# Sparsemax cross-attention with a residual cosine and sine feed-forward layer

A Trainium2 kernel in Tile, and a series of changes to it. Each change is traced through the code, then its result is given.

The kernel treats each of 8 batches as two groups of row tiles: half 0 has six 128-row tiles, half 1 has a leftover tile and six more. For each group `fill_tile` puts scaled score gaps into one of three `scores` buffers, `newton` rounds solve for the row threshold `u`, and `finish` turns the gaps into weights, transposes them and multiplies them with the values. A step `s` finishes group `s - 2`, updates groups `s - 1` and `s`, fills group `s + 1`, and works through `prep` and `tail` pieces; `run` merges these lists by fractional position. Groups `s - 2` and `s + 1` share a buffer, and `zip_longest` places each finishing piece in front of the filling piece of the same index. Tile draws the semaphores from the order in which the code emits reads and writes, and pools with fixed slot counts bound how many tiles are live.

## The inputs

The reference program's inputs, by name, type and shape:

~~~text
x: float32 [8, 100, 512]
ctx_1024: float32 [8, 722, 512]
L0_xattn_Wq: float32 [512, 512]
L0_xattn_bq: float32 [512]
L0_xattn_Wk: float32 [512, 512]
L0_xattn_bk: float32 [512]
L0_xattn_Wv: float32 [512, 512]
L0_xattn_bv: float32 [512]
L0_xattn_Wo: float32 [512, 512]
L0_xattn_bo: float32 [512]
L0_ffn_theta: float32 [512, 512]
L0_ffn_phi: float32 [512, 512]
L0_ffn_theta_noise: float32 [512, 512]
L0_ffn_phi_noise: float32 [512, 512]
~~~

## The kernel

This version passes the check below.

~~~python
import math
from contextlib import ExitStack
from itertools import zip_longest
import concourse.bass as bass
import concourse.tile as tile
from concourse import mybir
from concourse.bass import ds
from concourse.masks import make_identity
from concourse._compat import with_exitstack
FP = mybir.dt.float32
I32 = mybir.dt.int32
BF = mybir.dt.bfloat16
U8 = mybir.dt.uint8
AF = mybir.ActivationFunctionType
ALU = mybir.AluOpType
AX = mybir.AxisListType
PSUM = bass.MemoryType.PSUM
B, Q, S, DM = 8, 100, 722, 512
H, HD = 16, 32
P = 128
NG = DM // P
HG = P // HD
NR = HG * Q
NFULL = NR // P
LEFT = NR - NFULL * P
NT = NG * NFULL + 1
SH = S // 2
CK = 121
NC = 6
SP = CK * NC
GT = NFULL * 2 + 1
SCALE = HD ** -0.5
EPS = 1e-5
N_NEWTON = 5
N_NEWTON_ALL = 20
RESIDUAL = 4e-6
TWO_PI = 2.0 * math.pi
INV_2PI = 1.0 / TWO_PI
C1 = 6.28125
C2 = 1.93500518798828125e-3
C3 = TWO_PI - C1 - C2
MAGIC = 1.5 * 2.0 ** 23
@with_exitstack
def xattn_ffn(
    ctx: ExitStack,
    tc: tile.TileContext,
    x: bass.AP,
    ctxT: bass.AP,
    wq: bass.AP,
    bq: bass.AP,
    wk: bass.AP,
    bk: bass.AP,
    wv: bass.AP,
    bv: bass.AP,
    wo: bass.AP,
    bo: bass.AP,
    theta: bass.AP,
    phi: bass.AP,
    theta_noise: bass.AP,
    phi_noise: bass.AP,
    out: bass.AP,
):
    nc = tc.nc
    const = ctx.enter_context(tc.tile_pool(name="const", bufs=1))
    big = ctx.enter_context(tc.tile_pool(name="big", bufs=1))
    vpool = ctx.enter_context(tc.tile_pool(name="vpool", bufs=3))
    rows = ctx.enter_context(tc.tile_pool(name="rows", bufs=1))
    work = ctx.enter_context(tc.tile_pool(name="work", bufs=2))
    small = ctx.enter_context(tc.tile_pool(name="small", bufs=4))
    ps_sc = ctx.enter_context(tc.tile_pool(name="ps_sc", bufs=2, space=PSUM))
    ps_tr = ctx.enter_context(tc.tile_pool(name="ps_tr", bufs=1, space=PSUM))
    ps_m = ctx.enter_context(tc.tile_pool(name="ps_m", bufs=2, space=PSUM))
    ident = const.tile([P, P], FP, name="ident")
    make_identity(nc, ident)
    eps_t = const.tile([P, 1], FP, name="eps_t")
    nc.vector.memset(eps_t, EPS)
    half_pi = const.tile([P, 1], FP, name="half_pi")
    nc.vector.memset(half_pi, math.pi / 2)
    zero_b = const.tile([P, 1], FP, name="zero_b")
    nc.vector.memset(zero_b, 0.0)
    seg = const.tile([P, GT, 8], FP, name="seg")
    nc.vector.memset(seg, 1.0)
    nc.vector.memset(seg[:, :, 0:1], 0.0)
    inv_j = const.tile([P, GT, 8], FP, name="inv_j")
    for j in range(8):
        nc.vector.memset(inv_j[:, :, j : j + 1], 1.0 / (j + 1))
    resid = const.tile([P, B, NT], FP, name="resid")
    def load_w(w, name):
        t = const.tile([P, NG, DM], FP, name=name)
        nc.sync.dma_start(t, w.rearrange("(c p) f -> p c f", p=P))
        return t
    def load_bias_T(b, name):
        t = const.tile([P, NG], FP, name=name)
        nc.sync.dma_start(t, b)
        return t
    def load_bias_row(b, name):
        t = const.tile([P, DM], FP, name=name)
        nc.sync.dma_start(t, b.partition_broadcast(P))
        return t
    x_tiles = {}
    def load_x(b):
        x_t = rows.tile([Q, DM], FP, name="x_t", bufs=3)
        nc.sync.dma_start(x_t, x[ds(b, 1)].rearrange("o q d -> q (o d)"))
        return x_t
    def load_ctx(b):
        c_t = big.tile([P, NG, S], FP, name="c_t")
        nc.sync.dma_start(c_t, ctxT[ds(b, 1)].rearrange("o (c p) s -> p (o c) s", p=P))
        return c_t
    x_first = load_x(0)
    wq_sb = load_w(wq, "wq_sb")
    bq_sb = load_bias_T(bq, "bq_sb")
    c_first = load_ctx(0)
    wk_sb = load_w(wk, "wk_sb")
    bk_sb = load_bias_T(bk, "bk_sb")
    wv_sb = load_w(wv, "wv_sb")
    bv_sb = load_bias_row(bv, "bv_sb")
    bo_sb = load_bias_row(bo, "bo_sb")
    cos_sb = load_w(theta, "cos_sb")
    sin_sb = load_w(phi, "sin_sb")
    wo_sb = load_w(wo, "wo_sb")
    qb = [const.tile([P, 2, NR + HD - LEFT], FP, name=f"qb{i}") for i in range(2)]
    for t in qb:
        nc.gpsimd.memset(t, 0.0)
    scores = [const.tile([P, GT, SP], FP, name=f"scores{i}") for i in range(3)]
    for t in scores:
        nc.gpsimd.memset(t[:, :, S:], 0.0)
    def phases(w_sb, noise, quarter, bias_t, lo, hi):
        nv = noise.rearrange("(c p) f -> p c f", p=P)
        for c in range(NG):
            a = w_sb[:, c, :]
            n_t = rows.tile([P, DM], FP, name="n_t", tag="sq", bufs=2)
            nc.sync.dma_start(n_t, nv[:, c, :])
            nc.gpsimd.tensor_tensor(a, a, n_t, ALU.add)
            nc.gpsimd.tensor_scalar(n_t, a, INV_2PI, quarter, ALU.mult, ALU.add)
            nc.gpsimd.tensor_scalar(n_t, n_t, MAGIC, 1.0, ALU.add, ALU.mult)
            nc.gpsimd.tensor_scalar(n_t, n_t, -MAGIC, -1.0, ALU.add, ALU.mult)
            for part in (C1, C2, C3):
                m_t = rows.tile([P, DM], FP, name="m_t", tag="sq", bufs=2)
                nc.gpsimd.tensor_scalar(m_t, n_t, part, 1.0, ALU.mult, ALU.mult)
                nc.gpsimd.tensor_tensor(a, a, m_t, ALU.add)
            nc.gpsimd.tensor_scalar(a, a, hi, lo, ALU.min, ALU.max)
        for c in range(NG):
            nc.scalar.activation(w_sb[:, c, :], w_sb[:, c, :], AF.Sin, bias=bias_t)
    def layernorm(x_t):
        st = small.tile([Q, 6], FP, name="st")
        nc.vector.bn_stats(st, x_t)
        mv = small.tile([Q, 2], FP, name="mv")
        nc.vector.bn_aggr(mv, st)
        sd = small.tile([Q, 1], FP, name="sd")
        nc.scalar.activation(sd, mv[:, 1:2], AF.Sqrt, bias=eps_t[:Q])
        rs = small.tile([Q, 1], FP, name="rs")
        nc.vector.reciprocal(rs, sd)
        h_t = rows.tile([Q, DM], FP, name="h_t")
        nc.vector.tensor_scalar(h_t, x_t, mv[:, 0:1], rs, ALU.subtract, ALU.mult)
        pt = ps_m.tile([P, NG, P], FP, name="pm")
        for c in range(NG):
            nc.tensor.transpose(pt[:, c, :Q], h_t[:, c * P : (c + 1) * P], ident[:Q, :Q])
        hT = work.tile([P, NG, Q], FP, name="hT")
        nc.scalar.copy(hT, pt[:, :, :Q])
        return hT
    def loads(b, st):
        st["x"] = load_x(b)
        st["c"] = load_ctx(b)
    def norm(st):
        st["hT"] = layernorm(st["x"])
        nc.gpsimd.tensor_tensor(st["x"], st["x"], bo_sb[:Q], ALU.add)
    def queries(st, half):
        pq = ps_m.tile([P, NG, P], FP, name="pm")
        for k in range(2):
            g = 2 * half + k
            for c in range(NG):
                nc.tensor.matmul(
                    pq[:, k, :Q],
                    lhsT=wq_sb[:, c, g * P : (g + 1) * P],
                    rhs=st["hT"][:, c, :],
                    start=(c == 0),
                    stop=(c == NG - 1),
                )
        for j in range(HG):
            r = slice(j * HD, (j + 1) * HD)
            nc.vector.tensor_tensor(
                qb[half][r, :, j * Q : (j + 1) * Q],
                pq[r, :2, :Q],
                bq_sb[r, 2 * half : 2 * half + 2, None].to_broadcast([HD, 2, Q]),
                ALU.add,
            )
    def keys(st, g):
        if g % 2 == 0:
            st["k", g // 2] = big.tile([P, 2, S], FP, name=f"k_t{g // 2}")
        pk = ps_sc.tile([P, 2, 512], FP, name="psc")
        for i in range(2):
            for c in range(NG):
                nc.tensor.matmul(
                    pk[:, i, :SH],
                    lhsT=wk_sb[:, c, g * P : (g + 1) * P],
                    rhs=st["c"][:, c, i * SH : (i + 1) * SH],
                    start=(c == 0),
                    stop=(c == NG - 1),
                )
        nc.scalar.activation(
            st["k", g // 2][:, g % 2, :].rearrange("p (i s) -> p i s", i=2),
            pk[:, :, :SH],
            AF.Identity,
            bias=bk_sb[:, g : g + 1],
        )
    def values(st, c):
        if c == 0:
            st["v"] = vpool.tile([P, NC, DM], FP, name="v_t")
        n = min(CK, S - c * CK)
        pv = ps_m.tile([P, DM], FP, name="pm")
        for k in range(NG):
            nc.tensor.matmul(
                pv[:n],
                lhsT=st["c"][:, k, c * CK : c * CK + n],
                rhs=wv_sb[:, k, :],
                start=(k == 0),
                stop=(k == NG - 1),
            )
        nc.vector.tensor_tensor(st["v"][:n, c, :], pv[:n], bv_sb[:n], ALU.add)
    def prep(b, st, half):
        ks = [lambda g=g: keys(st, g) for g in (2 * half, 2 * half + 1)]
        if half == 0:
            return [lambda: norm(st), lambda: queries(st, 0), *ks]
        return [lambda: queries(st, 1), *ks] + [lambda c=c: values(st, c) for c in range(NC)]
    def tiles_of(half):
        t = [(g, c) for g in (2 * half, 2 * half + 1) for c in range(NFULL)]
        return [(None, NFULL), *t] if half else t
    def fill_tile(st, gr, i):
        g, c = gr["tiles"][i]
        psc = ps_sc.tile([P, 2, 512], FP, name="psc")
        for k in range(2):
            if g is not None:
                nc.tensor.matmul(
                    psc[:, k, :SH],
                    lhsT=qb[g // 2][:, g % 2, c * P : (c + 1) * P],
                    rhs=st["k", g // 2][:, g % 2, k * SH : (k + 1) * SH],
                    start=True,
                    stop=True,
                )
            else:
                for gg in range(NG):
                    nc.tensor.matmul(
                        psc[gg * HD : (gg + 1) * HD, k, :SH],
                        lhsT=qb[gg // 2][:, gg % 2, NFULL * P :],
                        rhs=st["k", gg // 2][:, gg % 2, k * SH : (k + 1) * SH],
                        start=True,
                        stop=True,
                    )
        top = gr["top"]
        nc.vector.max(top[:, i, :], psc[:, :, :SH])
        m_t = small.tile([P, 1], FP, name="m1")
        nc.vector.tensor_scalar(m_t, top[:, i, 0:1], SCALE, None, ALU.mult)
        nc.scalar.activation(
            gr["y"][:, i, :S].rearrange("p (k s) -> p k s", k=2),
            psc[:, :, :SH],
            AF.Identity,
            bias=m_t,
            scale=-SCALE,
        )
    def new_group(half, buf):
        return {
            "tiles": tiles_of(half),
            "y": scores[buf],
            "top": small.tile([P, GT, 8], FP, name="top", bufs=2),
        }
    def start_group(gr):
        n = len(gr["tiles"])
        top = gr["top"]
        y8 = small.tile([P, GT, 8], FP, name="y8", bufs=1)
        nc.vector.tensor_tensor(
            y8[:, :n], top[:, :n, 0:1].to_broadcast([P, n, 8]), top[:, :n], ALU.subtract
        )
        cs = small.tile([P, GT, 8], FP, name="cs", bufs=2)
        nc.vector.tensor_tensor_scan(
            cs[:, :n].rearrange("p t j -> p (t j)"),
            seg[:, :n].rearrange("p t j -> p (t j)"),
            y8[:, :n].rearrange("p t j -> p (t j)"),
            0.0,
            ALU.mult,
            ALU.add,
        )
        nc.vector.tensor_scalar(cs[:, :n], cs[:, :n], SCALE, 1.0, ALU.mult, ALU.add)
        nc.vector.tensor_tensor(cs[:, :n], cs[:, :n], inv_j[:, :n], ALU.mult)
        u = small.tile([P, GT], FP, name="u")
        nc.vector.tensor_reduce(u[:, :n], cs[:, :n], AX.X, ALU.min)
        gr["u"] = u
    def newton(gr):
        n = len(gr["tiles"])
        s_t = small.tile([P, GT], FP, name="s_t")
        n_t = small.tile([P, GT], FP, name="n_t")
        def sums(i):
            y, u = gr["y"][:, i, :S], gr["u"][:, i : i + 1]
            ja = work.tile([P, S], BF, name="ja", bufs=1)
            nc.scalar.activation(
                ja, y, AF.Relu, bias=u, scale=-1.0, accum_out=s_t[:, i : i + 1]
            )
            jv = work.tile([P, S], U8, name="jv", bufs=1)
            nc.vector.tensor_scalar(
                jv, y, u, None, ALU.is_lt, ALU.add, accum_out=n_t[:, i : i + 1]
            )
        def update():
            r = small.tile([P, GT], FP, name="r")
            nc.vector.reciprocal(r[:, :n], n_t[:, :n])
            d = small.tile([P, GT], FP, name="d")
            nc.vector.scalar_tensor_tensor(
                d[:, :n], s_t[:, :n], -1.0, r[:, :n], ALU.add, ALU.mult
            )
            u = small.tile([P, GT], FP, name="u")
            nc.vector.tensor_tensor(u[:, :n], gr["u"][:, :n], d[:, :n], ALU.subtract)
            gr["u"] = u
        return [lambda i=i: sums(i) for i in range(n)] + [update]
    def weights_tile(gr, i, sums):
        y = gr["y"][:, i, :]
        nc.scalar.activation(
            y[:, :S],
            y[:, :S],
            AF.Relu,
            bias=gr["u"][:, i : i + 1],
            scale=-1.0,
            accum_out=sums,
        )
        ptr = ps_tr.tile([P, 2, 512], FP, name="ptr")
        for c in range(NC):
            nc.tensor.transpose(
                ptr[:CK, c // 3, (c % 3) * P : (c % 3 + 1) * P],
                y[:, c * CK : (c + 1) * CK],
                ident,
            )
        aT = work.tile([P, NC, P], FP, name="aT")
        nc.vector.tensor_copy(
            aT[:CK].rearrange("p (k c) r -> p k (c r)", k=2), ptr[:CK, :, : 3 * P]
        )
        return aT
    def values_tile(st, gr, i, aT):
        g, c = gr["tiles"][i]
        oT = st["oT"]
        def product(dst, gg, lo, n):
            for k in range(NC):
                m = min(CK, S - k * CK)
                nc.tensor.matmul(
                    dst,
                    lhsT=st["v"][:m, k, gg * P : (gg + 1) * P],
                    rhs=aT[:m, k, lo : lo + n],
                    start=(k == 0),
                    stop=(k == NC - 1),
                )
        last = HG - 1
        if g is None:
            po = ps_m.tile([P, NG, P], FP, name="pm")
            for gg in range(NG):
                product(po[:, gg, :LEFT], gg, gg * HD, LEFT)
            nc.scalar.copy(oT[last * HD :, :, Q - LEFT :], po[last * HD :, :, :LEFT])
            return
        if c == 0:
            gr["po"] = ps_m.tile([P, DM], FP, name="pm")
        po = gr["po"]
        product(po[:, c * P : (c + 1) * P], g, 0, P)
        if c == NFULL - 1:
            for j in range(HG):
                n = Q if j < last else Q - LEFT
                nc.scalar.copy(
                    oT[j * HD : (j + 1) * HD, g, :n],
                    po[j * HD : (j + 1) * HD, j * Q : j * Q + n],
                )
    def tail(b, st):
        def residual():
            py = ps_m.tile([P, DM], FP, name="pm")
            for g in range(NG):
                nc.tensor.matmul(
                    py[:Q],
                    lhsT=st["oT"][:, g, :],
                    rhs=wo_sb[:, g, :],
                    start=(g == 0),
                    stop=(g == NG - 1),
                )
            nc.vector.tensor_tensor(st["x"], py[:Q], st["x"], ALU.add)
        def ffn():
            hT = layernorm(st["x"])
            sq = []
            for w_sb in (cos_sb, sin_sb):
                pr = ps_m.tile([P, DM], FP, name="pm")
                for c in range(NG):
                    nc.tensor.matmul(
                        pr[:Q],
                        lhsT=hT[:, c, :],
                        rhs=w_sb[:, c, :],
                        start=(c == 0),
                        stop=(c == NG - 1),
                    )
                s_t = rows.tile([Q, DM], FP, name="s_t", tag="sq", bufs=2)
                nc.scalar.activation(s_t, pr[:Q], AF.Square)
                sq.append(s_t)
            st["sq"] = sq
        def result():
            a, s_t = st["sq"]
            nc.gpsimd.tensor_tensor(a, a, s_t, ALU.add)
            nc.scalar.activation(a, a, AF.Sqrt)
            nc.gpsimd.tensor_tensor(a, a, st["x"], ALU.add)
            nc.gpsimd.dma_start(out[ds(b, 1)].rearrange("o q d -> q (o d)"), a)
        return [residual, ffn, result]
    def fill(st, gr):
        n = len(gr["tiles"])
        return [lambda i=i: fill_tile(st, gr, i) for i in range(n)] + [lambda: start_group(gr)]
    def finish(st, gr, sums):
        n = len(gr["tiles"])
        held = {}
        def piece(i):
            if "oT" not in st:
                st["oT"] = work.tile([P, NG, Q], FP, name="oT")
            if i < n:
                held[i] = weights_tile(gr, i, sums(i))
            if i > 0:
                values_tile(st, gr, i - 1, held.pop(i - 1))
        return [lambda i=i: piece(i) for i in range(n + 1)]
    def run(*lists):
        at = [((i + 0.5) / len(l), n, i) for n, l in enumerate(lists) for i in range(len(l))]
        for _, n, i in sorted(at):
            lists[n][i]()
    NH = 2 * B
    sts = [{} for _ in range(B)]
    sts[0] = {"x": x_first, "c": c_first}
    groups = {}
    FIRST = 2
    def updates(s, lo, hi):
        if s not in groups:
            return []
        gr, made = groups[s], {}
        def piece(k, i):
            if i == 0:
                made[k] = newton(gr)
            made[k][i]()
        n = len(gr["tiles"]) + 1
        return [[lambda k=k, i=i: piece(k, i) for i in range(n)] for k in range(lo, hi)]
    def filling(s):
        if s >= NH:
            return []
        groups[s] = new_group(s % 2, s % 3)
        return fill(sts[s // 2], groups[s])
    def finishing(s):
        if s not in groups:
            return []
        b, h = divmod(s, 2)
        at = h * len(tiles_of(0))
        return finish(sts[b], groups[s], lambda i: resid[:, b, at + i : at + i + 1])
    run(prep(0, sts[0], 0) + prep(0, sts[0], 1))
    run(filling(0))
    for s in range(NH + 2):
        b, h = divmod(s, 2)
        pieces = []
        if s == 0:
            pieces += [
                lambda: phases(cos_sb, theta_noise, 0.25, half_pi, -4.7123884, 1.5707960),
                lambda: phases(sin_sb, phi_noise, 0.0, zero_b, -3.1415925, 3.1415925),
            ]
        if h == 0 and b >= 2:
            pieces += tail(b - 2, sts[b - 2])
        if b + 1 < B:
            if h == 0:
                loads(b + 1, sts[b + 1])
            pieces += prep(b + 1, sts[b + 1], h)
        old, new = updates(s - 1, FIRST, N_NEWTON), updates(s, 0, FIRST)
        turns = []
        while old or new:
            turns += (old.pop(0) if len(old) > len(new) else new.pop(0))
        swap = [p for pair in zip_longest(finishing(s - 2), filling(s + 1)) for p in pair if p]
        run(swap, turns, pieces)
    for piece in tail(B - 1, sts[B - 1]):
        piece()
_ARGS = [
    "x", "ctx_1024", "L0_xattn_Wq", "L0_xattn_bq", "L0_xattn_Wk", "L0_xattn_bk", "L0_xattn_Wv",
    "L0_xattn_bv", "L0_xattn_Wo", "L0_xattn_bo", "L0_ffn_theta", "L0_ffn_phi",
    "L0_ffn_theta_noise", "L0_ffn_phi_noise",
]
def kernel(**inputs):
    import numpy as np
    import concourse.bacc as bacc
    from concourse.bass_utils import run_bass_kernel_spmd
    nc = bacc.Bacc("TRN2", target_bir_lowering=False, num_devices=1)
    arrays, args = {}, []
    for name in _ARGS:
        a = np.asarray(inputs[name])
        if name == "ctx_1024":
            a = a.transpose(0, 2, 1)
        elif name in ("L0_xattn_bq", "L0_xattn_bk"):
            a = a.reshape(NG, P).T
        a = np.ascontiguousarray(a)
        arrays[f"in_{name}"] = a
        args.append(
            nc.dram_tensor(f"in_{name}", a.shape, mybir.dt.from_np(a.dtype), kind="ExternalInput").ap()
        )
    args.append(nc.dram_tensor("out_0", (B, Q, DM), FP, kind="ExternalOutput").ap())
    with tile.TileContext(nc) as tc:
        xattn_ffn(tc, *args)
    r = run_bass_kernel_spmd(nc, [arrays], core_ids=[0])
    return r.results[0]["out_0"]
~~~

## The check

Each version is built for the chip and then run in the instruction-level simulator with its race detector on. The run must end, and the outputs must be finite and agree with the reference within bounds. A version can fail by a data race (a PSUM bank conflict among them), a semaphore race, a deadlock, NaN or inf, wrong values, a read of memory that it has not written, or a refusal by the build. The simulator fills memory that was never written with NaN and refuses most reads of bytes that still belong to an earlier tile. Tile gives a tile its slot at its first write; tiles of one tag take their slots in the order in which the code first writes them, while other ready work may be reordered; a deadlock over slots is found when the kernel is built.

## Change 1, to the kernel above

~~~diff
--- before.py
+++ after.py
@@ -462,8 +462,7 @@
         turns = []
         while old or new:
             turns += (old.pop(0) if len(old) > len(new) else new.pop(0))
-        swap = [p for pair in zip_longest(finishing(s - 2), filling(s + 1)) for p in pair if p]
-        run(swap, turns, pieces)
+        run(finishing(s - 2), filling(s + 1), turns, pieces)
     for piece in tail(B - 1, sts[B - 1]):
         piece()
 _ARGS = [
~~~

The change drops the `zip_longest` pairing of `finishing(s - 2)` with `filling(s + 1)` and gives `run` both as separate lists, placed by fractional position. Two things are to be checked: whether each `weights_tile` read of a tile in the shared `scores` buffer is emitted before the `fill_tile` write of that tile, and whether the `pm` slot held by `gr["po"]` leaves the other `pm` tiles able to proceed.

At step `s = 2` both lists work on `scores[0]`. `finishing(0)` has six tiles and so 7 pieces, `filling(3)` has seven tiles and so 8, and `run` sorts by `(i + 0.5) / len(l)`. `fill_tile` 0 stands at 0.5/8 = 0.0625 and `weights_tile` 0 at 0.5/7 = 0.0714. Batch 1's scores therefore land in tile 0 before group 0 reads it, and `weights_tile` then rewrites that tile in place.

Tile 0 of group 3 is the leftover tile. Columns 400 to 415 of `qb` stay zero, so 64 of its rows hold y = 0 throughout, and `weights_tile` turns each into group 0's `u` in every column. `start_group` gives these rows 1/8, the least `1.0 / (j + 1)`. Where the old `u` is 1/8 or more, `ALU.is_lt` counts nothing, `n_t` is 0 and `nc.vector.reciprocal(r[:, :n], n_t[:, :n])` yields infinity.

`gr["po"]` holds one `pm` slot over three pieces. Every other `pm` tile is filled and drained inside its own piece and uses the second slot, so that place holds; the infinity in `r` stands.

Verdict: it produces NaN or inf.

Result: the version produced NaN or inf.

~~~text
NonfiniteError: r_1511 has 61 nonfinite elements, 6.8080357142857135%
~~~

## Change 2, to the kernel above

~~~diff
--- before.py
+++ after.py
@@ -31,7 +31,7 @@
 GT = NFULL * 2 + 1
 SCALE = HD ** -0.5
 EPS = 1e-5
-N_NEWTON = 5
+N_NEWTON = 3
 N_NEWTON_ALL = 20
 RESIDUAL = 4e-6
 TWO_PI = 2.0 * math.pi
@@ -442,13 +442,14 @@
         b, h = divmod(s, 2)
         at = h * len(tiles_of(0))
         return finish(sts[b], groups[s], lambda i: resid[:, b, at + i : at + i + 1])
-    run(prep(0, sts[0], 0) + prep(0, sts[0], 1))
-    run(filling(0))
+    first = prep(0, sts[0], 1)
+    run(prep(0, sts[0], 0))
+    run(filling(0), first[:3])
     for s in range(NH + 2):
         b, h = divmod(s, 2)
         pieces = []
         if s == 0:
-            pieces += [
+            pieces += first[3:] + [
                 lambda: phases(cos_sb, theta_noise, 0.25, half_pi, -4.7123884, 1.5707960),
                 lambda: phases(sin_sb, phi_noise, 0.0, zero_b, -3.1415925, 3.1415925),
             ]
@@ -456,7 +457,7 @@
             pieces += tail(b - 2, sts[b - 2])
         if b + 1 < B:
             if h == 0:
-                loads(b + 1, sts[b + 1])
+                pieces.append(lambda: loads(b + 1, sts[b + 1]))
             pieces += prep(b + 1, sts[b + 1], h)
         old, new = updates(s - 1, FIRST, N_NEWTON), updates(s, 0, FIRST)
         turns = []
@@ -466,6 +467,31 @@
         run(swap, turns, pieces)
     for piece in tail(B - 1, sts[B - 1]):
         piece()
+    off = const.tile([P, B * NT], FP, name="off")
+    nc.vector.tensor_scalar(off, resid.rearrange("p b t -> p (b t)"), -1.0, None, ALU.add)
+    nc.vector.tensor_tensor(off, off, off, ALU.mult)
+    worst = small.tile([P, 1], FP, name="worst", bufs=1)
+    nc.vector.tensor_reduce(worst, off, AX.X, ALU.max)
+    pw = ps_m.tile([P, DM], FP, name="pm")
+    nc.tensor.transpose(pw[:1, :P], worst, ident)
+    most = small.tile([1, 1], FP, name="most", bufs=1)
+    nc.vector.tensor_reduce(most, pw[:1, :P], AX.X, ALU.max)
+    again = small.tile([1, 1], I32, name="again", bufs=1)
+    nc.vector.tensor_scalar(again, most, RESIDUAL * RESIDUAL, None, ALU.is_gt)
+    flag = nc.values_load(again[0:1, 0:1], min_val=0, max_val=1)
+    with tc.If(flag > 0):
+        with tc.For_i(0, B) as b:
+            st = {}
+            loads(b, st)
+            run(prep(b, st, 0) + prep(b, st, 1))
+            for half in range(2):
+                gr = new_group(half, half)
+                run(fill(st, gr))
+                for _ in range(N_NEWTON_ALL):
+                    run(newton(gr))
+                spare = small.tile([P, GT], FP, name="spare", bufs=2)
+                run(finish(st, gr, lambda i: spare[:, i : i + 1]))
+            run(tail(b, st))
 _ARGS = [
     "x", "ctx_1024", "L0_xattn_Wq", "L0_xattn_bq", "L0_xattn_Wk", "L0_xattn_bk", "L0_xattn_Wv",
     "L0_xattn_bv", "L0_xattn_Wo", "L0_xattn_bo", "L0_ffn_theta", "L0_ffn_phi",
~~~

The change cuts `N_NEWTON` to 3, moves part of the first batch's `prep` and the `loads` calls into interleaved lists, and adds a conditional recomputation driven by `resid`. Two things are to be checked: whether each tile that `prep` and `filling` read is written before its read in the new order, and whether every row left unconverged after three rounds raises `flag` and is correctly recomputed.

`first` holds nine pieces: one `queries`, two `keys`, six `values`. `run(prep(0, sts[0], 0))` writes `hT`, `qb[0]` and `k_t0`, and the six tiles of `filling(0)` read only `qb[0]` and `k_t0`. `first[:3]` writes `qb[1]` and `k_t1` in a `run` that ends before step 0 emits `filling(1)`, their first reader. In step 0 the six `values` precede `loads`, which precedes `norm`. The leftover tile stands at 0.5/8, the `queries` that rewrites `qb[0]` at 10.5/13. Each read follows its write.

`weights_tile` accumulates every row's sum into `resid`, and a converged row sums to 1. Six plus seven columns per batch fill all 13 of `NT`. The squared offset is reduced over the columns, transposed, reduced over 128 partitions and compared with `RESIDUAL * RESIDUAL`, so a single row off by more than 4e-6 sets `flag`.

Then `For_i` reloads all eight batches, rebuilds `qb`, keys, values and scores, runs 20 rounds from a fresh `start_group`, and `tail` stores `out` again. Nothing of the three-round result enters that pass.

Verdict: it passes the check.

Result: the version passed the check.

## Change 3, to the kernel above

~~~diff
--- before.py
+++ after.py
@@ -135,7 +135,7 @@
             nc.gpsimd.tensor_scalar(n_t, n_t, MAGIC, 1.0, ALU.add, ALU.mult)
             nc.gpsimd.tensor_scalar(n_t, n_t, -MAGIC, -1.0, ALU.add, ALU.mult)
             for part in (C1, C2, C3):
-                m_t = rows.tile([P, DM], FP, name="m_t", tag="sq", bufs=2)
+                m_t = rows.tile([P, DM], FP, name="m_t", tag="sq", bufs=3)
                 nc.gpsimd.tensor_scalar(m_t, n_t, part, 1.0, ALU.mult, ALU.mult)
                 nc.gpsimd.tensor_tensor(a, a, m_t, ALU.add)
             nc.gpsimd.tensor_scalar(a, a, hi, lo, ALU.min, ALU.max)
@@ -261,16 +261,16 @@
         return {
             "tiles": tiles_of(half),
             "y": scores[buf],
-            "top": small.tile([P, GT, 8], FP, name="top", bufs=2),
+            "top": small.tile([P, GT, 8], FP, name="top"),
         }
     def start_group(gr):
         n = len(gr["tiles"])
         top = gr["top"]
-        y8 = small.tile([P, GT, 8], FP, name="y8", bufs=1)
+        y8 = small.tile([P, GT, 8], FP, name="y8")
         nc.vector.tensor_tensor(
             y8[:, :n], top[:, :n, 0:1].to_broadcast([P, n, 8]), top[:, :n], ALU.subtract
         )
-        cs = small.tile([P, GT, 8], FP, name="cs", bufs=2)
+        cs = small.tile([P, GT, 8], FP, name="cs")
         nc.vector.tensor_tensor_scan(
             cs[:, :n].rearrange("p t j -> p (t j)"),
             seg[:, :n].rearrange("p t j -> p (t j)"),
@@ -294,7 +294,7 @@
             nc.scalar.activation(
                 ja, y, AF.Relu, bias=u, scale=-1.0, accum_out=s_t[:, i : i + 1]
             )
-            jv = work.tile([P, S], U8, name="jv", bufs=1)
+            jv = work.tile([P, S], FP, name="jv", bufs=1)
             nc.vector.tensor_scalar(
                 jv, y, u, None, ALU.is_lt, ALU.add, accum_out=n_t[:, i : i + 1]
             )
~~~

The change requests three slots for `m_t` under tag `sq`, lets `top`, `y8` and `cs` take the four slots of `small`, and makes `jv` float32. Two things are to be checked: whether the `sq` requests of `n_t`, `m_t` and `s_t` remain compatible within one tag, and whether all pools together still fit in the usable bytes of an SBUF partition.

In `phases`, iteration `c = 0` first requests `n_t` from `rows` with `tag="sq", bufs=2`. The same iteration, at part `C1`, requests `m_t` with `tag="sq", bufs=3`, and `s_t` in `ffn` asks for two. Tiles of one tag share one set of `bufs` slots, so the tag has a single count. The first request fixes it at two, and the `m_t` call contradicts it. The pool cannot honour both, and the build stops at that `tile()` call, in the first `phases` of step 0.

The space holds a second fault. With 32-byte padding, `const` takes 122,496 bytes per partition, `big` 23,136, `vpool` 36,864 and `rows`, even with two `sq` slots, 12,288. The float32 `jv` brings `work` to 16,928, and four slots each of `top`, `y8` and `cs` bring `small` to 3,968. The total is 215,680 bytes against about 212,800 in about 208 KiB.

A pool's size is known only when all its tags have been requested, after the whole body. The `m_t` request in step 0 comes earlier, so the conflicting count is what the build meets first.

Verdict: the build refuses it.

Result: the version was refused by the build.

~~~text
AssertionError: In a pool, same tags must have the same bufs, align_bytes and offset, but bufs 3 != 2 or align_bytes 32 != 32 or offset None != None for sq
  line 466, in xattn_ffn: run(swap, turns, pieces)
  line 418, in run: lists[n][i]()
  line 452, in <lambda>: lambda: phases(cos_sb, theta_noise, 0.25, half_pi, -4.7123884, 1.5707960),
  line 138, in phases: m_t = rows.tile([P, DM], FP, name="m_t", tag="sq", bufs=3)
~~~

## Change 4, to the kernel above

~~~diff
--- before.py
+++ after.py
@@ -266,11 +266,11 @@
     def start_group(gr):
         n = len(gr["tiles"])
         top = gr["top"]
-        y8 = small.tile([P, GT, 8], FP, name="y8", bufs=1)
+        y8 = small.tile([P, GT, 8], FP, name="y8")
         nc.vector.tensor_tensor(
             y8[:, :n], top[:, :n, 0:1].to_broadcast([P, n, 8]), top[:, :n], ALU.subtract
         )
-        cs = small.tile([P, GT, 8], FP, name="cs", bufs=2)
+        cs = small.tile([P, GT, 8], FP, name="cs")
         nc.vector.tensor_tensor_scan(
             cs[:, :n].rearrange("p t j -> p (t j)"),
             seg[:, :n].rearrange("p t j -> p (t j)"),
~~~

The change removes the explicit slot counts of `y8` and `cs` in `start_group`, so that both take the four slots of the pool `small`. Two things are to be checked: whether all pools together still fit in the usable bytes of an SBUF partition, and whether each `cs` tile keeps its contents until `tensor_reduce` has read it into `u`.

Tiles are padded to 32 bytes per partition. `const` takes 122,496 bytes, of which the three `scores` tiles are 61,056 and the six weight tiles 49,152. `big` takes 23,136, `vpool` 36,864, `rows` 12,288 and `work` 14,752, together 209,536. The Trainium skill's page "SBUF — State Buffer" gives 224 KiB less 16 KiB of descriptor scratch, about 208 KiB or 212,800 bytes, so about 3,300 bytes are left for `small`.

In `small`, the ten tags `st`, `mv`, `sd`, `rs`, `m1`, `u`, `s_t`, `n_t`, `r` and `d` take 4 × 32 bytes each, 1,280 in all. `top` keeps two slots of 224 bytes, 448. `y8` and `cs` now inherit `bufs=4`, 896 each. The sum is 3,520 bytes, about 200 more than the room left.

`cs` is written by the scan, scaled twice in place and read by `nc.vector.tensor_reduce(u[:, :n], cs[:, :n], AX.X, ALU.min)`, all inside one `start_group`. Its slot is held until that read, so its contents are safe. The pool `small` still cannot be placed, and the build refuses the kernel.

Verdict: the build refuses it.

Result: the version was refused by the build.

~~~text
ValueError: Not enough space for pool "small" with 3.4375 kb per partition, max_allocated=0 in MemoryType.SB. There was 3.21875 kb per partition left
  Pool allocated at kernel.py:69
  line 493, in kernel: xattn_ffn(tc, *args)
~~~

## Change 5, to the kernel above

~~~diff
--- before.py
+++ after.py
@@ -16,7 +16,7 @@
 AX = mybir.AxisListType
 PSUM = bass.MemoryType.PSUM
 B, Q, S, DM = 8, 100, 722, 512
-H, HD = 16, 32
+HD = 32
 P = 128
 NG = DM // P
 HG = P // HD
@@ -97,7 +97,6 @@
         t = const.tile([P, DM], FP, name=name)
         nc.sync.dma_start(t, b.partition_broadcast(P))
         return t
-    x_tiles = {}
     def load_x(b):
         x_t = rows.tile([Q, DM], FP, name="x_t", bufs=3)
         nc.sync.dma_start(x_t, x[ds(b, 1)].rearrange("o q d -> q (o d)"))
@@ -217,7 +216,7 @@
                 stop=(k == NG - 1),
             )
         nc.vector.tensor_tensor(st["v"][:n, c, :], pv[:n], bv_sb[:n], ALU.add)
-    def prep(b, st, half):
+    def prep(st, half):
         ks = [lambda g=g: keys(st, g) for g in (2 * half, 2 * half + 1)]
         if half == 0:
             return [lambda: norm(st), lambda: queries(st, 0), *ks]
@@ -442,13 +441,14 @@
         b, h = divmod(s, 2)
         at = h * len(tiles_of(0))
         return finish(sts[b], groups[s], lambda i: resid[:, b, at + i : at + i + 1])
-    run(prep(0, sts[0], 0) + prep(0, sts[0], 1))
-    run(filling(0))
+    first = prep(sts[0], 1)
+    run(prep(sts[0], 0))
+    run(filling(0), first[:3])
     for s in range(NH + 2):
         b, h = divmod(s, 2)
         pieces = []
         if s == 0:
-            pieces += [
+            pieces += first[3:] + [
                 lambda: phases(cos_sb, theta_noise, 0.25, half_pi, -4.7123884, 1.5707960),
                 lambda: phases(sin_sb, phi_noise, 0.0, zero_b, -3.1415925, 3.1415925),
             ]
@@ -456,8 +456,8 @@
             pieces += tail(b - 2, sts[b - 2])
         if b + 1 < B:
             if h == 0:
-                loads(b + 1, sts[b + 1])
-            pieces += prep(b + 1, sts[b + 1], h)
+                pieces.append(lambda: loads(b + 1, sts[b + 1]))
+            pieces += prep(sts[b + 1], h)
         old, new = updates(s - 1, FIRST, N_NEWTON), updates(s, 0, FIRST)
         turns = []
         while old or new:
~~~

The change overlaps the second half of the first batch's `prep` with `filling(0)` and step 0, turns `loads` into a piece, and removes unused names and the `b` argument of `prep`. Two things are to be checked: whether `values` of one batch has read `c_t` before the next `loads` rewrites it, and whether `fill_tile` of the leftover tile reads `qb` and the keys before the next batch overwrites them.

`c_t` has one slot in `big`. In step 0 `pieces` holds 13 entries: six `values` of batch 0, two `phases`, `loads`, `norm`, `queries` and two `keys`. `run` keeps the order within a list, so batch 0's `values` at indices 0 to 5 read `c_t` before `loads` at index 8 rewrites it. For later batches `values` belongs to `prep(sts[b + 1], 1)` in an odd step, and the next `loads` comes in the even step after it. `loads` also stands directly in front of `norm`, which takes `st["x"]` when it is called.

The leftover tile is piece 0 of an odd group's filling and reads both `qb` tiles and both key tiles. In step 0 it stands at 0.5/8, and the next batch's `queries` at 10.5/13. In step 2 it stands at 1.5/15 against 2.5/5, and in later even steps at 1.5/15 against 5.5/8; the `keys` follow `queries`. `qb[1]` and `k_t1` are rewritten only in the odd step that follows.

Inside `prep` only `st` and `half` are used, and all three calls pass those two. Both places hold.

Verdict: it passes the check.

Result: the version passed the check.

## Change 6, on top of change 2

~~~diff
--- before.py
+++ after.py
@@ -442,14 +442,13 @@
         b, h = divmod(s, 2)
         at = h * len(tiles_of(0))
         return finish(sts[b], groups[s], lambda i: resid[:, b, at + i : at + i + 1])
-    first = prep(0, sts[0], 1)
-    run(prep(0, sts[0], 0))
-    run(filling(0), first[:3])
+    run(prep(0, sts[0], 0) + prep(0, sts[0], 1))
+    run(filling(0))
     for s in range(NH + 2):
         b, h = divmod(s, 2)
         pieces = []
         if s == 0:
-            pieces += first[3:] + [
+            pieces += [
                 lambda: phases(cos_sb, theta_noise, 0.25, half_pi, -4.7123884, 1.5707960),
                 lambda: phases(sin_sb, phi_noise, 0.0, zero_b, -3.1415925, 3.1415925),
             ]
~~~

The change restores the serial start, in which the whole `prep` of the first batch runs before `filling(0)`, and keeps `loads` as a piece and the conditional recomputation. Two things are to be checked: whether `loads` for the next batch is emitted after the last read of `c_t` and before `norm`, and whether the leftover tile of `filling(1)` reads `qb[0]` before `queries` of the next batch rewrites it.

`run(prep(0, sts[0], 0) + prep(0, sts[0], 1))` is one list, so batch 0's four `keys` and six `values` have all read `c_t` before the loop over `s` begins. In step 0 `pieces` has seven entries: two `phases`, `loads`, `norm`, `queries` and two `keys`. `loads` at index 2 follows every read of batch 0's `c_t` and precedes `norm` at index 3, which takes `st["x"]` when called. For later batches `values` runs in an odd step and the next `loads` in the following even step, again directly before `norm`.

`filling(1)` gives 8 pieces in step 0, where `finishing(-2)` is empty. Its leftover tile is piece 0, at 0.5/8 = 0.06, and reads `qb[0]`, `qb[1]` and both key tiles. The `queries` of batch 1 that rewrites `qb[0]` stands at 4.5/7 = 0.64, and its `keys` later still. The other six tiles of `filling(1)` read `qb[1]` and `k_t1`, which batch 1 rewrites in step 1.

In step 2 the leftover tile stands at 1.5/15 against 2.5/5, and in later even steps at 1.5/15 against 5.5/8. Both places hold.

Verdict: it passes the check.

Result: the version passed the check.
